# A change to a kernel

A Trainium2 kernel in raw Bass. Each change is traced through the code before it is run; then its result is given, and at the end why.

## The inputs

From the reference program:

~~~python
kernel_name = 'mk_metaformer_d1_conv_nchw1024_d4a4d3'
~~~

The reference program's inputs, by name, type and shape:

~~~text
x: float32 [1, 1024, 64, 64]
L0_conv_log_A: float32 [64]
L0_conv_dt_w: float32 [1, 64]
L0_conv_dt_b: float32 [1]
L0_conv_ln_w: float32 [64, 64]
L0_conv_ln_b: float32 [64, 64]
L0_ffn_in_proj_w: float32 [4096, 1024]
L0_ffn_conv1d_w: float32 [2048, 1, 4]
L0_ffn_conv1d_bias: float32 [2048]
L0_ffn_x_proj_w: float32 [96, 2048]
L0_ffn_dt_proj_w: float32 [2048, 64]
L0_ffn_dt_proj_bias: float32 [2048]
L0_ffn_A_log: float32 [2048, 16]
L0_ffn_D: float32 [2048]
L0_ffn_conv1d_b_w: float32 [2048, 1, 4]
L0_ffn_conv1d_b_bias: float32 [2048]
L0_ffn_x_proj_b_w: float32 [96, 2048]
L0_ffn_dt_proj_b_w: float32 [2048, 64]
L0_ffn_dt_proj_b_bias: float32 [2048]
L0_ffn_A_b_log: float32 [2048, 16]
L0_ffn_D_b: float32 [2048]
L0_ffn_out_proj_w: float32 [1024, 2048]
~~~

## The kernel

This version passes the check below. Parts that the changes do not touch are left out, as marked.

~~~python
from contextlib import ExitStack
import concourse.bass as bass
from concourse import mybir
F32 = mybir.dt.float32
ALU = mybir.AluOpType
ACT = mybir.ActivationFunctionType
P = 128
C = 1024
HW = 4096
ROW = 64
NT = HW // P
KT = C // P
DI = 2048
DB = DI // P
NS = 16
R = 64
XO = R + 2 * NS
T = 512
NCH = HW // T
TB = T // P
TAPS = 4
HALO = TAPS - 1
# ... lines 23 to 31 stand in the diff
LOAD = 16
def ds(start, n):
    return bass.ds(start, n)
def hold(eng, sem, value, passed):
    eng.wait_ge(sem, value)
    eng.sem_inc(passed, 1)
class Scope:
# ... lines 39 to 48 left out
    def sb(self, name, shape):
        return self.stack.enter_context(self.nc.sbuf_tensor(f"{self.stage}_{name}", shape, F32))
    def ps(self, name, shape):
        return self.stack.enter_context(self.nc.psum_tensor(f"{self.stage}_{name}", shape, F32))
    def sem(self, name):
        self.sems.append(self.nc.alloc_semaphore(f"{self.stage}_{name}"))
        return self.sems[-1]
    def block(self):
        return self.stack.enter_context(self.nc.Block())
def stage_channel_norm(nc, passed, xn, ident, mean_w, mean_ps, x_d):
    NX = 3
    FULL, LEFT = NT // NX, NT % NX
    with Scope(nc, "n1") as sc:
        xin = sc.sb("xin", [P, NX, KT, P])
        zero = sc.sb("zero", [P, 512])
        stats = sc.sb("stats", [P, NX, 2, 6])
        mv = sc.sb("mv", [P, NX, 2])
# ... lines 66 to 73 left out
        block = sc.block()
        @block.gpsimd
        def _(pool):
            nc.gpsimd.memset(ident[:], 0.0).then_inc(const_ready, 1)
            pool.wait_ge(const_ready, 1)
            nc.gpsimd.affine_select(out=ident[:], in_=ident[:], compare_op=ALU.not_equal, fill=1.0, base=0,
                                    pattern=[[-1, P]], channel_multiplier=1).then_inc(const_ready, 1)
            nc.gpsimd.memset(mean_w[:], 1.0 / HW).then_inc(const_ready, 1)
            nc.gpsimd.memset(zero[:], 0.0).then_inc(const_ready, 1)
        @block.sync
        def _(sp):
            for i in range(NX):
                sp.dma_start(xin[:, i], x_v[:, :, i * P:(i + 1) * P]).then_inc(x_loaded[i], LOAD)
            def reload(j, i):
                sp.wait_ge(transposed, j * NX + i + 1)
                sp.dma_start(xin[:, i], x_v[:, :, ds(j * (NX * P) + (NX + i) * P, P)]).then_inc(x_loaded[i], LOAD)
            with sp.Fori(0, FULL - 1) as j:
                for i in range(NX):
                    reload(j, i)
            for i in range(LEFT):
                reload(FULL - 1, i)
        @block.tensor
        def _(pe):
# ... lines 97 to 122 left out
        def _(dve):
# ... lines 124 to 149 left out
        def _(act):
            def root(j, i):
                act.wait_ge(var_ready, j * NX + i + 1)
                nc.scalar.activation(std[:, i:i + 1], mv[:, i, 1:2], ACT.Sqrt).then_inc(std_ready, 1)
            with act.Fori(0, FULL) as j:
                for i in range(NX):
                    root(j, i)
            for i in range(LEFT):
                root(FULL, i)
def stage_pixel_variance(nc, xn, mean_w, mean_ps, rstd2):
    with Scope(nc, "n2") as sc:
        sq = sc.sb("sq", [P, 2, C])
        zero = sc.sb("zero", [P, 512])
# ... lines 163 to 165 left out
        block = sc.block()
        @block.gpsimd
        def _(pool):
            nc.gpsimd.memset(zero[:], 0.0).then_inc(zero_ready, 1)
        @block.vector
        def _(dve):
            with dve.Fori(0, NT) as t:
                nc.vector.tensor_tensor(xn[:, ds(t * C, C)], xn[:, ds(t * C, C)], mean_ps[:],
                                        ALU.subtract).then_inc(centred, 1)
            dve.wait_ge(var_done, 1)
            nc.vector.tensor_scalar(rstd2[:], var_ps[:], EPS_HW, None, ALU.add).then_inc(chain, 1)
            dve.wait_ge(chain, 2)
            nc.vector.reciprocal(rstd2[:], rstd2[:]).then_inc(chain, 1)
        @block.scalar
        def _(act):
            with act.Fori(0, NT // 2) as j:
                for s in range(2):
                    act.wait_ge(zero_ready, 1)
                    act.wait_ge(summed, j * 2 + s + 1)
                    act.wait_ge(centred, j * 2 + s + 1)
                    nc.scalar.activation(sq[:, s], xn[:, ds(j * (2 * C) + s * C, C)], ACT.Square).then_inc(squared, 1)
            act.wait_ge(chain, 1)
            nc.scalar.activation(rstd2[:], rstd2[:], ACT.Sqrt).then_inc(chain, 1)
        @block.tensor
        def _(pe):
# ... lines 191 to 204 left out
def stage_channel_scan(nc, passed, xn, ident, rstd2, mv, x_d, lnw_d, lnb_d, dtw_d, dtb_d, loga_d):
    with Scope(nc, "n3") as sc:
# ... lines 207 to 209 left out
        mag = sc.sb("mag", [P, 2, C])
# ... lines 211 to 219 left out
        sp_done, decay_done, scan_done = sc.sem("sp_done"), sc.sem("decay_done"), sc.sem("scan_done")
        transposed, added, chain = sc.sem("transposed"), sc.sem("added"), sc.sem("chain")
        achain, setup = sc.sem("achain"), sc.sem("setup")
        x_v = x_d.rearrange("(k p) t -> p k t", p=P)
        block = sc.block()
        @block.sync
        def _(sp):
            for dst, src in ((lnw, lnw_d), (lnb, lnb_d), (aneg, loga_d), (dtw, dtw_d), (dtb, dtb_d)):
                sp.dma_start(dst[:], src).then_inc(par_loaded, LOAD)
            for s in range(2):
                sp.dma_start(xin[:, s], x_v[:, :, s * P:(s + 1) * P]).then_inc(x_loaded[s], LOAD)
            with sp.Fori(0, NT // 2 - 1) as j:
                for s in range(2):
                    sp.wait_ge(transposed, j * 2 + s + 1)
                    sp.dma_start(xin[:, s], x_v[:, :, ds(j * (2 * P) + (2 + s) * P, P)]).then_inc(x_loaded[s], LOAD)
        @block.gpsimd
        def _(pool):
            with pool.Fori(0, NT) as t:
                nc.gpsimd.tensor_tensor(xn[:, ds(t * C, C)], xn[:, ds(t * C, C)], rstd2[:],
                                        ALU.mult).then_inc(scaled, 1)
        @block.vector
        def _(dve):
# ... lines 242 to 302 left out
        def _(act):
# ... lines 304 to 310 left out
            with act.Fori(0, NT // 2) as j:
# ... lines 312 to 320 left out
                for s in range(2):
                    act.wait_ge(par_loaded, 5 * LOAD)
                    act.wait_ge(sp_done, j * 2 + s + 1)
                    act.wait_ge(scan_done, j * 2 + s + 1)
                    nc.scalar.activation(decay[:, s], sp_[:, s], ACT.Exp,
                                         scale=aneg[:, ds(j * 2 + s, 1)]).then_inc(decay_done, 1)
        @block.tensor
        def _(pe):
# ... lines 329 to 337 left out
            def transpose(j):
                for s in range(2):
                    pe.wait_ge(x_loaded[s], (j + 1) * LOAD)
                    pe.wait_ge(added, j * 2 + s + 1)
                    for k in range(KT):
                        last = nc.tensor.matmul(xt[:, s, k * P:(k + 1) * P], xin[:, s, k], ident[:], is_transpose=True,
                                                start=(k % 4 == 0), stop=(k % 4 == 3))
                    last.then_inc(transposed, 1)
            pe.wait_ge(setup, 4)
            dt_rows(0, False)
            with pe.Fori(0, NT // 2 - 1) as j:
# ... lines 349 to 355 stand in the diff
        hn_out, x_out = sc.sb("hn_out", [P, 2, C]), sc.sb("x_out", [P, 2, C])
        zero = sc.sb("zero", [P, DB * NS])
        hn_ps, x_ps = sc.ps("hn_ps", [P, 2, C]), sc.ps("x_ps", [P, 2, C])
        zero_ready, zero_stored = sc.sem("zero_ready"), sc.sem("zero_stored")
# ... lines 360 to 367 left out
        block = sc.block()
        @block.gpsimd
        def _(pool):
            nc.gpsimd.memset(zero[:], 0.0).then_inc(zero_ready, 1)
            with pool.Fori(0, NT // 2) as j:
                for s in range(2):
                    pool.wait_ge(x_t, j * 2 + s + 1)
                    nc.gpsimd.tensor_copy(xs[:, s], xn[:, ds(j * (2 * C) + s * C, C)]).then_inc(x_moved, 1)
        @block.vector
        def _(dve):
            dve.sem_inc(x_copied, 2)
            nc.vector.tensor_scalar(rstd[:], mv3[:, :, 1], EPS_T, None, ALU.add).then_inc(chain, 1)
            dve.wait_ge(chain, 2)
            nc.vector.reciprocal(rstd[:], rstd[:]).then_inc(chain, 1)
            dve.wait_ge(chain, 3)
            nc.vector.scalar_tensor_tensor(nmr[:], mv3[:, :, 0], -1.0, rstd[:], ALU.mult,
                                           ALU.mult).then_inc(stats_ready, 1)
            with dve.Fori(0, NT // 2) as j:
                for s in range(2):
                    dve.wait_ge(x_t, j * 2 + s + 3)
                    dve.wait_ge(x_stored[s], (j + 1) * LOAD)
                    nc.vector.tensor_copy(x_out[:, s], x_ps[:, s]).then_inc(x_copied, 1)
        @block.scalar
        def _(act):
# ... lines 392 to 394 left out
            with act.Fori(0, NT // 2) as j:
                for s in range(2):
                    act.wait_ge(stats_ready, 1)
                    act.wait_ge(hn_t, j * 2 + s + 1)
                    nc.scalar.activation(hn[:, s], xn[:, ds(j * (2 * C) + s * C, C)], ACT.Identity,
                                         bias=nmr[:, ds(j * 2 + s, 1)],
                                         scale=rstd[:, ds(j * 2 + s, 1)]).then_inc(normed, 1)
# ... lines 402 to 406 left out
        def _(pe):
            pe.sem_inc(hn_t, 2)
            pe.sem_inc(x_t, 2)
# ... lines 410 to 423 left out
        @block.sync
        def _(sp):
            for s in range(2):
                sp.sem_inc(hn_stored[s], LOAD)
                sp.sem_inc(x_stored[s], LOAD)
            sp.wait_ge(zero_ready, 1)
# ... lines 430 to 438 stand in the diff
                    sp.dma_start(x1_v[:, :, ds(j * (2 * P) + s * P, P)],
                                 x_out[:, s].rearrange("p (k t) -> p k t", t=P)).then_inc(x_stored[s], LOAD)
# ... lines 441 to 452 stand in the diff
        hn = sc.sb("hn", [P, KT, T])
        win = sc.sb("win", [P, 2, KT, P])
        diag = sc.sb("diag", [P, 2, TAPS, P])
        wx = sc.sb("wx", [P, 2, XO])
        convp = sc.sb("convp", [P, 2, TAPS + 1])
# ... lines 458 to 460 left out
        zero = sc.sb("zero", [P, T])
        proj = sc.sb("proj", [XO, T])
        bcast_b, bcast_c = sc.sb("bcast_b", [P, NS, T]), sc.sb("bcast_c", [P, NS, T])
# ... lines 464 to 470 stand in the diff
        delta, u, du, ud = (sc.sb(n, [P, 2, T]) for n in ("delta", "u", "du", "ud"))
        w = sc.sb("w", [P, NW, G, T])
        hc = sc.sb("hc", [P, NOUT, T])
        hs, hp = sc.sb("hs", [P, NP, T]), sc.sb("hp", [P, NP, T])
# ... lines 475 to 477 left out
        yT = sc.ps("yT", [P, TB, P])
        proj_ps = sc.ps("proj_ps", [P, T])
        misc = sc.ps("misc", [P, T])
        names = ("setup", "hn_loaded", "diag_done", "in_mm", "in_copied", "conv_mm", "xc_copied", "proj_mm",
                 "proj_closed", "proj_copied", "bc_stored", "dt_mm", "dt_read", "v_done", "abs_exp", "ln_done",
                 "aneg_step", "pre_step", "du_done", "ud_done", "exp_done", "w_done", "scan_done", "hc_done", "h_saved",
                 "h_saved_dve", "hc_used", "hp_done", "hp_used", "yT_copied", "stored", "passed")
        S = {n: sc.sem(n) for n in names}
        b_loaded, c_loaded = [sc.sem(f"b_loaded{g}") for g in range(NG)], [sc.sem(f"c_loaded{g}") for g in range(NG)]
# ... lines 487 to 493 stand in the diff
        def col(k):
            return t0(k) + HALO
# ... lines 496 to 505 stand in the diff
            prologue()
            with eng.Fori(0, DB // 2) as j:
                pair(eng, j, j, a=True, b=False)
            between()
            with eng.Fori(0, NCH - 1) as k:
                with eng.Fori(0, DB // 2 - 1) as j:
                    pair(eng, k * (DB // 2) + j, j, a=True, b=True, k=k)
                pair(eng, k * (DB // 2) + DB // 2 - 1, DB // 2 - 1, a=True, b=True, k=k, end=True)
            with eng.Fori(0, DB // 2 - 1) as j:
                pair(eng, (NCH - 1) * (DB // 2) + j, j, a=False, b=True, k=NCH - 1)
            pair(eng, NCH * (DB // 2) - 1, DB // 2 - 1, a=False, b=True, k=NCH - 1, end=True)
        def a_pair(m, b):
# ... lines 518 to 525 stand in the diff
        block = sc.block()
        @block.sync
        def _(sp):
            def load_win(s, db):
                sp.dma_start(win[:, s], win_d[ds(db, 1)].rearrange("o p k d -> (o p) k d")).then_inc(win_in[s], LOAD)
            def load_hn(k):
                sp.dma_start(hn[:], hnT_d.rearrange("(k p) t -> p k t", p=P)[:, :, ds(t0(k), T)]
                             ).then_inc(S["hn_loaded"], LOAD)
            def load_a(s, db, k, with_win=True):
                if first and with_win:
                    load_win(s, db)
                if first:
                    halo = x[:, s, T:T + HALO]
                    sp.dma_start(halo, x_pad_d[ds(db * P, P), ds(col(k) + T, HALO)]).then_inc(a_in[s], LOAD)
                else:
                    sp.dma_start(x[:, s], x_pad_d[ds(db * P, P), ds(t0(k), T + HALO)]).then_inc(a_in[s], LOAD)
                sp.dma_start(wx[:, s], wx_d[ds(db, 1)].rearrange("o p k -> (o p) k")).then_inc(a_in[s], LOAD)
                sp.dma_start(convp[:, s], convp_d[ds(db, 1)].rearrange("o p k -> (o p) k")).then_inc(a_in[s], LOAD)
            def load_p(s, u_, db):
                sp.dma_start(wdt[:, s], wdt_d[ds(db, 1)].rearrange("o p k -> (o p) k")).then_inc(p_in[s], LOAD)
                sp.dma_start(par[:, s], par_d[ds(db, 1)].rearrange("o p k -> (o p) k")).then_inc(p_in[s], LOAD)
# ... lines 547 to 553 stand in the diff
                hold(sp, S["proj_copied"], k + 1, S["passed"])
                sp.dma_start(bc_d[ds(k, 1)].rearrange("o n t -> (o n) t"), proj[R:XO, :]).then_inc(S["bc_stored"], LOAD)
                hold(sp, S["bc_stored"], k * LOAD + LOAD, S["passed"])
                for c, g in ((0, 0), (0, 1), (1, 0), (0, 2), (1, 1), (0, 3), (1, 2), (1, 3)):
                    if hn_chunk is not None and (c, g) == (0, 2):
                        load_hn(hn_chunk)
# ... lines 560 to 567 stand in the diff
            def pair(eng, m, j, a, b, k=None, end=False, more=True):
                n = stores[a, b]
                ma = a_pair(m, b)
                ka = 0 if not b else k + 1
                start = base[a, b] + (m * (2 * n) if b and a or not b else (m - (NCH - 1) * (DB // 2)) * (2 * n))
# ... lines 573 to 576 left out
                for s in range(2):
                    db = j * 2 + s
                    ua, ub = ma * 2 + s, m * 2 + s
# ... lines 580 to 584 left out
                    if b:
                        hold(sp, S["yT_copied"], ub + 1, S["passed"])
                        sp.dma_start(yT_d[ds(ub, 1)].rearrange("o p t d -> (o p) t d"),
                                     y_out[:, 1 - s]).then_inc(S["stored"], LOAD)
                    if a:
                        if first:
                            hold(sp, S["in_copied"], ua + 3, S["passed"])
                            sp.dma_start(x_pad_d[ds(db * P, P), ds(col(ka), T)],
                                         x[:, s, x_at:x_at + T]).then_inc(S["stored"], LOAD)
# ... lines 594 to 596 left out
                    if a:
                        hold(sp, S["xc_copied"], ua + 3, S["passed"])
                        sp.dma_start(xc_d[ds(ua, 1)].rearrange("o p k -> (o p) k"),
                                     xc_out[:, s]).then_inc(S["stored"], LOAD)
                    if a and b and end and s == 1:
                        broadcast(k + 1, ub)
                    if b:
                        if not first:
# ... lines 605 to 619 stand in the diff
                    if nxt2:
                        load_b(s, ub + 2, db2)
            def between():
                for s in range(2):
                    load_p(s, s, s)
                for s in range(2):
                    load_b(s, s, s)
                broadcast(0, hn_chunk=1 if first else 0)
                for s in range(2):
                    load_a(s, s, 1)
# ... lines 630 to 648 left out
            sp.dma_start(yT_d[NCH * DB], y_out[:, 1]).then_inc(S["stored"], LOAD)
            hold(sp, S["stored"], all_stores * LOAD + LOAD, S["passed"])
        @block.tensor
        def _(pe):
            def dt_matmul(s, loads):
                pe.wait_ge(p_in[s], loads)
                nc.tensor.matmul(misc[:], wdt[:, s], proj[0:R, :], start=True, stop=True).then_inc(S["dt_mm"], 1)
            def in_proj(s, ma, m, chunk_loads, i0, i1, bank=misc[:]):
                if i0 == 0:
                    pe.wait_ge(win_in[s], (ma + 1 if first else m + 1) * LOAD)
                    pe.wait_ge(S["hn_loaded"], chunk_loads)
                for i in range(i0, i1):
                    last = nc.tensor.matmul(bank, win[:, s, i], hn[:, i], start=(i == 0), stop=(i == KT - 1))
# ... lines 662 to 668 stand in the diff
                    pe.wait_ge(a_in[s], (ma + 1) * (NA * LOAD))
                for i in range(TAPS):
                    last = nc.tensor.matmul(bank, diag[:, s, i], x[:, s, tap_at[i]:tap_at[i] + T], start=(i == 0),
                                            stop=(i == TAPS - 1))
                last.then_inc(S["conv_mm"], 1)
# ... lines 674 to 682 left out
            def pair(eng, m, j, a, b, k=None, end=False):
# ... lines 684 to 695 left out
                for s in range(2):
                    ua, ub = ma * 2 + s, m * 2 + s
                    nxt = a or not (end and s == 1)
                    late = a and end and s == 1
# ... lines 700 to 703 left out
                    for n in range(NS):
# ... lines 705 to 740 left out
                        if n in VN:
                            i = VN.index(n)
                            pe.wait_ge(S["hc_done"], m * (2 * NV) + s * NV + i + 4)
                            if i == 0:
                                pe.wait_ge(S["yT_copied"], ub + 1)
# ... lines 746 to 750 left out
                        if n in POOL_AT:
                            i = POOL_AT.index(n)
                            pe.wait_ge(S["hp_done"], m * (2 * NP) + s * NP + i + 1 + NP)
# ... lines 754 to 757 left out
                            last.then_inc(S["hp_used"], 1)
            def between():
                close_projection()
                pe.wait_ge(S["proj_copied"], 1)
                dt_matmul(0, NPL * LOAD)
                open_projection()
            def prologue():
# ... lines 765 to 771 stand in the diff
        @block.scalar
        def _(act):
            def dt_read(s, b_p1):
                act.wait_ge(S["dt_mm"], b_p1)
                nc.scalar.activation(v[:], misc[:], ACT.Identity, bias=par[:, s, 0:1]).then_inc(S["dt_read"], 1)
            def softplus_tail(s, b_p1, step):
                if step == 0:
                    act.wait_ge(S["v_done"], b_p1)
                    nc.scalar.activation(mag[:], v[:], ACT.Abs, bias=par[:, s, 0:1]).then_inc(S["abs_exp"], 1)
                    nc.scalar.activation(aneg[:, s], par[:, s, 1:1 + NS], ACT.Exp).then_inc(S["aneg_step"], 1)
                elif step == 1:
                    nc.scalar.activation(v[:], v[:], ACT.Relu, bias=par[:, s, 0:1]).then_inc(S["abs_exp"], 1)
                    act.wait_ge(S["abs_exp"], b_p1 * 3 - 1)
                    nc.scalar.activation(mag[:], mag[:], ACT.Exp, scale=-1.0).then_inc(S["abs_exp"], 1)
                    act.wait_ge(S["aneg_step"], b_p1 * 2 - 1)
                    nc.scalar.mul(aneg[:, s], aneg[:, s], -1.0).then_inc(S["aneg_step"], 1)
# ... lines 788 to 793 stand in the diff
                    act.wait_ge(a_in[s], (ma + 1) * (NA * LOAD))
                    out = x[:, s, x_at:x_at + T]
                else:
                    act.wait_ge(b_in[s], (m + 1) * (NB * LOAD))
                    out = z_out[:, s]
                nc.scalar.activation(out, bank, ACT.Copy).then_inc(S["in_copied"], 1)
            def xc_copy(s, ma, bank=misc[:]):
                act.wait_ge(a_in[s], (ma + 1) * (NA * LOAD))
                act.wait_ge(S["conv_mm"], ma * 2 + s + 3)
                nc.scalar.activation(xc_out[:, s], bank, ACT.Identity,
                                     bias=convp[:, s, TAPS:TAPS + 1]).then_inc(S["xc_copied"], 1)
            def proj_copy(chunk):
                act.wait_ge(S["proj_closed"], chunk + 1)
                nc.scalar.activation(proj[:], proj_ps[0:XO, :], ACT.Copy).then_inc(S["proj_copied"], 1)
            def yT_copy(s, b):
                act.wait_ge(S["hp_used"], b * NP + NP)
                nc.scalar.activation(y_out[:, s], yT[:], ACT.Copy).then_inc(S["yT_copied"], 1)
            def pair(eng, m, j, a, b, k=None, end=False):
# ... lines 812 to 817 stand in the diff
                        xc_copy(s, ma, da[:, s])
                    return
                for s in range(2):
# ... lines 821 to 827 stand in the diff
                            act.wait_ge(S["pre_step"], m * 4 + s * 2 + 2)
                            act.wait_ge(S["aneg_step"], m * 4 + s * 2 + 2)
# ... lines 830 to 851 stand in the diff
                            in_copy(1, ma, m)
                        if a and not end and n == 14:
                            xc_copy(s, ma)
                        if late and n == 0:
                            xc_copy(0, ma)
                        if late and n == 4:
# ... lines 858 to 860 left out
            def between():
                proj_copy(0)
                act.wait_ge(p_in[0], NPL * LOAD)
                dt_read(0, 1)
                for step in range(3):
                    softplus_tail(0, 1, step)
# ... lines 867 to 967 stand in the diff
                        dve.wait_ge(c_loaded[n // G], k * LOAD + LOAD)
                        dve.wait_ge(S["scan_done"], m * 32 + p + 1 + SCR)
                        dve.wait_ge(S["hc_used"], m * (2 * NV) + i + 1)
# ... lines 971 to 998 stand in the diff
    with Scope(nc, "out") as sc:
        wout = sc.sb("wout", [P, KT, DB, P])
# ... lines 1001 to 1005 left out
        zero, one, minus = sc.sb("zero", [P, T]), sc.sb("one", [P, T]), sc.sb("minus", [P, T])
# ... lines 1007 to 1013 left out
        block = sc.block()
        def chunks(eng, prepare, project, ahead=0):
            def step(c, g, q):
                q2 = q + ahead
                if q2 < KT:
                    prepare(c + 1, 1 - g, q2)
                elif not (isinstance(c, int) and c + 2 == NCH):
                    prepare(c + 2, g, q2 - KT)
                project(c, g, q)
            for q in range(KT):
                prepare(0, 0, q)
            for q in range(ahead):
                prepare(1, 1, q)
            with eng.Fori(0, NCH // 2 - 1) as i:
                for g in range(2):
                    for q in range(KT):
                        step(i * 2 + g, g, q)
            for q in range(KT):
                step(NCH - 2, 0, q)
            for q in range(KT):
                project(NCH - 1, 1, q)
        @block.sync
        def _(sp):
# ... lines 1037 to 1059 left out
        def _(pool):
            nc.gpsimd.memset(zero[:], 0.0).then_inc(const_ready, 1)
            nc.gpsimd.memset(one[:], 1.0).then_inc(const_ready, 1)
            nc.gpsimd.memset(minus[:], -1.0).then_inc(const_ready, 1)
            def prepare(c, g, q):
                for s in range(2):
                    pool.wait_ge(y_loaded[s], c * (KT * 3 * LOAD) + (q + 1) * 3 * LOAD)
                    nc.gpsimd.tensor_tensor(yf[:, s], yf[:, s], yb[:, s], ALU.add).then_inc(summed, 1)
            chunks(pool, prepare, lambda c, g, q: None)
        @block.scalar
        def _(act):
            def prepare(c, g, q):
                for s in range(2):
                    act.wait_ge(y_loaded[s], c * (KT * 3 * LOAD) + (q + 1) * 3 * LOAD)
                    nc.scalar.activation(sz[:, s], z[:, s], ACT.Silu).then_inc(silu_done, 1)
            chunks(act, prepare, lambda c, g, q: None)
        @block.tensor
        def _(pe):
# ... lines 1078 to 1097 left out
        def _(dve):
# ... lines 1099 to 1108 left out
            def project(c, g, q):
# ... lines 1110 to 1119 left out
                nc.vector.copy_predicated(o[:, s], test[:, s].bitcast(u32), zero[:]).then_inc(o_step, 1)
# ... lines 1121 to 1127 left out
                nc.vector.tensor_tensor(o[:, s], o[:, s], x1[:, s], ALU.add).then_inc(o_done, 1)
            chunks(dve, prepare, project)
def metaformer(nc, x, dt_w, dt_b, log_a, ln_w, ln_b, winx, winz, wout, wx, wdt, convp, par, skip, out):
    def scratch(name, shape):
        return nc.dram_tensor(name, shape, F32).ap()
    hnT, x1T = scratch("hnT", (C, HW)), scratch("x1T", (C, HW))
# ... lines 1134 to 1140 stand in the diff
        passed = top.sem("passed")
        with Scope(nc, "norm") as sc:
            xn = sc.sb("xn", [P, NT * C])
            mv = sc.sb("mv", [P, NT * 2])
            mean_w = sc.sb("mean_w", [P, P])
            rstd2 = sc.sb("rstd2", [P, C])
            with Scope(nc, "mean") as ms:
                mean_ps = ms.ps("mean_ps", [P, C])
# ... lines 1149 to 1159 stand in the diff
    import concourse.bacc as bacc
    from concourse.bass_utils import run_bass_kernel_spmd
# ... lines 1162 to 1188 left out
    both = {n: [ap[f"{n}0"], ap[f"{n}1"]] for n in ("wx", "wdt", "convp", "par", "skip")}
# ... lines 1190 to 1193 left out
~~~

## The check

Each version is built for the chip and then run in the instruction-level simulator with its race detector on. The run must end, and the outputs must be finite and agree with the reference within bounds. A version can fail by a data race, a semaphore race, a deadlock, NaN or inf, wrong values, a read of memory that it has not written, or a refusal by the build. The simulator fills memory that was never written with NaN and refuses most reads of bytes that still belong to an earlier tile.

## Change 1, to the kernel above

~~~diff
--- before.py
+++ after.py
@@ -23,9 +23,10 @@
 G = 4
 NG = NS // G
 NOUT = 6
-VN = [n for n in range(NS) if n % G]
-PN = [n for n in range(NS) if n % G == 0]
+PN = [0, 3, 6, 9]
+VN = [n for n in range(NS) if n not in PN]
 NV, NP = len(VN), len(PN)
+NACT = 14
 NW = 4
 EPS_C, EPS_HW, EPS_T = 1e-6, 1e-5, 1e-5
 FMAX = 3.4028234663852886e38
@@ -349,7 +350,7 @@
                 dt_rows(j + 1, True)
                 transpose(j)
             transpose(NT // 2 - 1)
-def stage_token_norm(nc, xn, ident, mv, hnT_d, x1T_d, x_pad_d, state_ds):
+def stage_token_norm(nc, xn, ident, mv, hnT_d, x1T_d, x_pad_d):
     with Scope(nc, "n4") as sc:
         rstd, nmr = sc.sb("rstd", [P, NT]), sc.sb("nmr", [P, NT])
         hn, xs = sc.sb("hn", [P, 2, C]), sc.sb("xs", [P, 2, C])
@@ -430,9 +431,6 @@
             for side in (0, HALO + HW):
                 sp.dma_start(x_pad_d[:, side:side + HALO].rearrange("(b p) t -> p b t", p=P),
                              zero[:, 0:DB * HALO].rearrange("p (b t) -> p b t", t=HALO)).then_inc(zero_stored, LOAD)
-            for state_d in state_ds:
-                sp.dma_start(state_d[0:DB].rearrange("u p n -> p u n"),
-                             zero[:].rearrange("p (u n) -> p u n", n=NS)).then_inc(zero_stored, LOAD)
             with sp.Fori(0, NT // 2) as j:
                 for s in range(2):
                     sp.wait_ge(x_copied, j * 2 + s + 3)
@@ -441,12 +439,12 @@
                     sp.wait_ge(hn_copied, j * 2 + s + 3)
                     sp.dma_start(hn_v[:, :, ds(j * (2 * P) + s * P, P)],
                                  hn_out[:, s].rearrange("p (k t) -> p k t", t=P)).then_inc(hn_stored[s], LOAD)
-            sp.wait_ge(zero_stored, 4 * LOAD)
+            sp.wait_ge(zero_stored, 2 * LOAD)
             for s in range(2):
                 sp.wait_ge(x_stored[s], (NT // 2 + 1) * LOAD)
                 sp.wait_ge(hn_stored[s], (NT // 2 + 1) * LOAD)
 def stage_scan(nc, rev, ident, hnT_d, win_d, wx_d, wdt_d, convp_d, par_d, skip_d,
-               x_pad_d, xc_d, z_d, bc_d, state_d, yT_d):
+               x_pad_d, xc_d, z_d, bc_d, yT_d):
     name = "bwd" if rev else "fwd"
     first = rev
     with Scope(nc, name) as sc:
@@ -464,7 +462,7 @@
         par, skip = sc.sb("par", [P, 2, 1 + NS]), sc.sb("skip", [P, 2, 1])
         wdt = sc.sb("wdt", [R, 2, P])
         xc = sc.sb("xc", [P, 2, T])
-        state_in, state_out = sc.sb("state_in", [P, 2, NS]), sc.sb("state_out", [P, 2, NS])
+        state = sc.sb("state", [P, DB * NS])
         aneg = sc.sb("aneg", [P, 2, NS])
         v = sc.sb("v", [P, T])
         mag = sc.sb("mag", [P, T])
@@ -487,7 +485,7 @@
         a_in, p_in, b_in, win_in = ([sc.sem(f"{n}{s}") for s in range(2)] for n in ("a_in", "p_in", "b_in", "win_in"))
         NA = 3
         NPL = 3
-        NB = 2
+        NB = 1
         SCR = 4 * NW - 3
         def t0(k):
             return (NCH - 1) * T - k * T if rev else k * T
@@ -496,10 +494,12 @@
         def flip(ap):
             return ap[:, ::-1] if rev else ap
         last_col = 0 if rev else T - 1
+        def state_at(j, s, n, count=1):
+            return state[:, ds(j * (2 * NS) + s * NS + n, count)]
         def h_slot(s, n):
             if n in PN:
                 return hs[:, PN.index(n)]
-            return h[:, (s * NV + VN.index(n)) % 3]
+            return h[:, VN.index(n) % 3]
         x_at = 0 if rev else HALO
         tap_at = [HALO - k if rev else k for k in range(TAPS)]
         def chunks(eng, pair, between, prologue):
@@ -518,8 +518,8 @@
             return m + DB // 2 if b else m
         LATE = 5
         IN, IN2, CONV, PROJ = 2, 7, 9, 15
-        POOL_AT = [5, 9, 13, 15]
-        stores = {(True, False): (2 if first else 1), (True, True): 4, (False, True): (2 if first else 3)}
+        POOL_AT = [5, 9, 10, 15]
+        stores = {(True, False): (2 if first else 1), (True, True): 3, (False, True): (1 if first else 2)}
         base = {(True, False): 0, (True, True): DB * stores[True, False],
                 (False, True): DB * stores[True, False] + DB * (NCH - 1) * stores[True, True]}
         all_stores = base[False, True] + DB * stores[False, True]
@@ -547,7 +547,6 @@
                 sp.dma_start(xc[:, s], xc_d[ds(u_, 1)].rearrange("o p k -> (o p) k")).then_inc(p_in[s], LOAD)
             def load_b(s, u_, db):
                 sp.dma_start(skip[:, s], skip_d[ds(db, 1)].rearrange("o p k -> (o p) k")).then_inc(b_in[s], LOAD)
-                sp.dma_start(state_in[:, s], state_d[ds(u_, 1)].rearrange("o p k -> (o p) k")).then_inc(b_in[s], LOAD)
                 if not first:
                     load_win(s, db)
             def broadcast(k, ub=None, hn_chunk=None):
@@ -560,8 +559,9 @@
                     if ub is not None and c == 0:
                         hold(sp, S["w_done"], ub * NS + g * G + G, S["passed"])
                     elif ub is not None:
-                        hold(sp, S["hc_done"], ub * NV + (g + 1) * (G - 1) + 3, S["passed"])
-                        hold(sp, S["hp_done"], ub * NP + g + 1 + NP, S["passed"])
+                        in_v, in_p = (sum(n < (g + 1) * G for n in ns) for ns in (VN, PN))
+                        hold(sp, S["hc_done"], ub * NV + in_v + 3, S["passed"])
+                        hold(sp, S["hp_done"], ub * NP + in_p + NP, S["passed"])
                     dst, sem = ((bcast_b, b_loaded), (bcast_c, c_loaded))[c]
                     src = bc_d[ds(k, 1)][:, c * NS + g * G:c * NS + (g + 1) * G].rearrange("o n t -> (o n) t")
                     sp.dma_start(dst[:, g * G:(g + 1) * G], src.partition_broadcast(P)).then_inc(sem[g], LOAD)
@@ -605,15 +605,11 @@
                             hold(sp, S["in_copied"], ub + 3, S["passed"])
                             sp.dma_start(z_d[ds(db * P, P), ds(t0(k), T)],
                                          z_out[:, s]).then_inc(S["stored"], LOAD)
-                        hold(sp, S["h_saved"], m * 26 + s * 13 + 26, S["passed"])
-                        hold(sp, S["h_saved_dve"], m * 6 + s * 3 + 6, S["passed"])
-                        sp.dma_start(state_d[ds(ub + DB, 1)].rearrange("o p k -> (o p) k"),
-                                     state_out[:, s]).then_inc(S["stored"], LOAD)
                     hold(sp, S["stored"], start * LOAD + (s + 1) * n * LOAD, S["passed"])
                     if a:
                         hold(sp, S["proj_mm"], ua + 1, S["passed"])
                     if b:
-                        hold(sp, S["exp_done"], ub * NS + NS, S["passed"])
+                        hold(sp, S["exp_done"], ub * NS + (2 * NS + 1), S["passed"])
                         hold(sp, S["ud_done"], ub + 2, S["passed"])
                     if nxt2 and a and (more or not end):
                         load_a(s, db2, ka + 1 if end else ka)
@@ -662,7 +658,7 @@
                 if i1 == KT:
                     last.then_inc(S["in_mm"], 1)
             def convolution(s, ma, bank=misc[:]):
-                pe.wait_ge(S["diag_done"], ma * 2 + s + 1)
+                pe.wait_ge(S["diag_done"], ma * (2 * TAPS) + s * TAPS + TAPS)
                 if first:
                     pe.wait_ge(S["in_copied"], ma * 2 + s + 3)
                 else:
@@ -765,7 +761,7 @@
                 pe.sem_inc(S["hc_used"], NOUT)
                 pe.sem_inc(S["hp_used"], NP)
                 pe.sem_inc(S["conv_mm"], 2)
-                pe.wait_ge(S["setup"], 2)
+                pe.wait_ge(S["setup"], 3)
                 open_projection()
             chunks(pe, pair, between, prologue)
             close_projection()
@@ -788,6 +784,14 @@
                 elif step == 2:
                     act.wait_ge(S["abs_exp"], b_p1 * 3)
                     nc.scalar.activation(mag[:], mag[:], ACT.Ln, bias=1.0).then_inc(S["ln_done"], 1)
+            def diagonal(s, ma, tap):
+                if tap == 0:
+                    act.wait_ge(a_in[s], (ma + 1) * (NA * LOAD))
+                    act.wait_ge(S["conv_mm"], ma * 2 + s + 1)
+                nc.scalar.activation(diag[:, s, tap], ident[:], ACT.Copy,
+                                     scale=convp[:, s, tap:tap + 1]).then_inc(S["diag_done"], 1)
+                nc.scalar.activation(diag[:, s, tap + 1], ident[:], ACT.Copy,
+                                     scale=convp[:, s, tap + 1:tap + 2]).then_inc(S["diag_done"], 1)
             def in_copy(s, ma, m, bank=misc[:]):
                 act.wait_ge(S["in_mm"], (ma if first else m) * 2 + s + 1)
                 if first:
@@ -812,6 +816,8 @@
                 ma = a_pair(m, b)
                 if not b:
                     for s in range(2):
+                        diagonal(s, ma, 0)
+                        diagonal(s, ma, 2)
                         if first:
                             in_copy(s, ma, m, h[:, s])
                     for s in range(2):
@@ -821,7 +827,8 @@
                     nxt = a or not (end and s == 1)
                     late = a and end and s == 1
                     with_in = a or not first
-                    ln_steps = (LATE + 5, LATE + 6, LATE + 7) if late else (5, 6, 9)
+                    read_at = LATE + 3 if late else 1
+                    ln_steps = (LATE + 5, LATE + 6, LATE + 7) if late else (6, 7, 9)
                     for n in range(NS):
                         act.wait_ge(S["scan_done"], m * 32 + (s * 16 + n - 1 + SCR))
                         if n == 0:
@@ -830,22 +837,23 @@
                             act.wait_ge(b_in[s], (m + 1) * (NB * LOAD))
                         nc.scalar.activation(da[:, n % 2], delta[:, s], ACT.Exp,
                                              scale=aneg[:, s, n:n + 1]).then_inc(S["exp_done"], 1)
-                        if n >= 3:
-                            q = n - 3
-                            if q in VN:
-                                act.wait_ge(S["hc_done"], m * (2 * NV) + s * NV + VN.index(q) + 4)
-                            nc.scalar.activation(state_out[:, s, q:q + 1], h_slot(s, q)[:, last_col:last_col + 1],
+                        if n >= 2:
+                            nc.scalar.activation(state_at(j, s, n - 2), h_slot(s, n - 2)[:, last_col:last_col + 1],
                                                  ACT.Copy).then_inc(S["h_saved"], 1)
                         if n == 2:
                             yT_copy(1 - s, m * 2 + s)
-                        if n == 12:
+                        if n == 5:
                             nc.scalar.activation(ud[:, s], u[:, s], ACT.Copy,
                                                  scale=skip[:, s]).then_inc(S["ud_done"], 1)
-                        if nxt and n == ln_steps[0] - 2:
+                        if nxt and n == read_at:
                             act.wait_ge(p_in[1 - s], (m + s) * (NPL * LOAD) + NPL * LOAD)
                             dt_read(1 - s, m * 2 + s + 2)
                         if nxt and n in ln_steps:
                             softplus_tail(1 - s, m * 2 + s + 2, ln_steps.index(n))
+                        if a and n in (3, 4) and not (end and s == 1):
+                            diagonal(s, ma, (n - 3) * 2)
+                        if a and end and s == 0 and n in (11, 12):
+                            diagonal(1, ma, (n - 11) * 2)
                         if with_in and not (end and s == 1) and n == (8 if end else 10):
                             in_copy(s, ma, m)
                         if with_in and end and s == 0 and n == 13:
@@ -867,101 +875,114 @@
             def prologue():
                 act.sem_inc(S["in_copied"], 2)
                 act.sem_inc(S["xc_copied"], 2)
-                act.sem_inc(S["h_saved"], 13)
+                act.sem_inc(S["exp_done"], NS + 1)
+                act.sem_inc(S["h_saved"], NACT)
+                nc.scalar.preload_act_table_set("natural_log_exp_and_others")
                 act.sem_inc(S["ud_done"], 1)
-                act.wait_ge(S["setup"], 2)
+                act.wait_ge(S["setup"], 3)
             chunks(act, pair, between, prologue)
             act.wait_ge(S["stored"], all_stores * LOAD)
             yT_copy(1, NCH * DB)
         @block.gpsimd
         def _(pool):
-            def diagonal(s, ma):
-                pool.wait_ge(a_in[s], (ma + 1) * (NA * LOAD))
-                pool.wait_ge(S["conv_mm"], ma * 2 + s + 1)
-                nc.gpsimd.tensor_tensor(diag[:, s], ident[:].unsqueeze(1).to_broadcast([P, TAPS, P]),
-                                        convp[:, s, 0:TAPS].unsqueeze(2).to_broadcast([P, TAPS, P]),
-                                        ALU.mult).then_inc(S["diag_done"], 1)
+            def clip_v(b):
+                hold(pool, S["dt_read"], b + 1, S["passed"])
+                nc.gpsimd.tensor_scalar(v[:], v[:], 1e-5, 1.0, ALU.max, ALU.min).then_inc(S["v_done"], 1)
+            def scan_input(s, b, p_loads):
+                pool.wait_ge(S["ln_done"], b + 1)
+                pool.wait_ge(S["abs_exp"], b * 3 + 3)
+                pool.wait_ge(S["exp_done"], b * NS + 1)
+                nc.gpsimd.tensor_tensor(delta[:, s], v[:], mag[:], ALU.add).then_inc(S["pre_step"], 1)
+                pool.wait_ge(p_in[s], p_loads)
+                hold(pool, S["ud_done"], b, S["passed"])
+                nc.gpsimd.tensor_scalar(u[:, s], xc[:, s], 10.0, -10.0, ALU.min, ALU.max).then_inc(S["pre_step"], 1)
+                pool.wait_ge(S["pre_step"], b * 2 + 2)
+                nc.gpsimd.tensor_tensor(du[:, s], delta[:, s], u[:, s], ALU.mult).then_inc(S["du_done"], 1)
+            def weigh_b(s, b, g, chunk, single=False):
+                pool.wait_ge(S["du_done"], b + 1)
+                pool.wait_ge(b_loaded[g], chunk * LOAD + LOAD)
+                pool.wait_ge(S["scan_done"], b * NS + (g * G + G - NW * G + SCR))
+                if single:
+                    for i in range(G):
+                        nc.gpsimd.tensor_tensor(w[:, g, i], du[:, s], bcast_b[:, g * G + i],
+                                                ALU.mult).then_inc(S["w_done"], 1)
+                else:
+                    nc.gpsimd.tensor_tensor(w[:, g], du[:, s].unsqueeze(1).to_broadcast([P, G, T]),
+                                            bcast_b[:, g * G:(g + 1) * G], ALU.mult).then_inc(S["w_done"], G)
+            def weigh_c(b, i, chunk):
+                n = PN[i]
+                pool.wait_ge(c_loaded[n // G], chunk * LOAD + LOAD)
+                pool.wait_ge(S["scan_done"], b * NS + (n + 1 + SCR))
+                pool.wait_ge(S["hp_used"], b * NP + i + 1)
+                nc.gpsimd.tensor_tensor(hp[:, i], hs[:, i], bcast_c[:, n], ALU.mult).then_inc(S["hp_done"], 1)
+            def pair(eng, m, j, a, b, k=None, end=False):
+                if not b:
+                    return
+                for s in range(2):
+                    ub = m * 2 + s
+                    nxt = a or not (end and s == 1)
+                    late = a and end and s == 1
+                    k2 = k + 1 if late else k
+                    p_loads = (m + s) * (NPL * LOAD) + NPL * LOAD
+                    weigh_b(s, ub, 2, k)
+                    weigh_c(ub, 0, k)
+                    if nxt and not late:
+                        clip_v(ub + 1)
+                    weigh_b(s, ub, 3, k)
+                    weigh_c(ub, 1, k)
+                    weigh_c(ub, 2, k)
+                    if late:
+                        clip_v(ub + 1)
+                        weigh_c(ub, 3, k)
+                    if nxt:
+                        scan_input(1 - s, ub + 1, p_loads)
+                        weigh_b(1 - s, ub + 1, 0, k2, single=late)
+                    if not late:
+                        weigh_c(ub, 3, k)
+                    if nxt:
+                        weigh_b(1 - s, ub + 1, 1, k2)
+            def between():
+                clip_v(0)
+                scan_input(0, 0, NPL * LOAD)
+                weigh_b(0, 0, 0, 0, single=True)
+                weigh_b(0, 0, 1, 0)
+            def prologue():
+                pool.sem_inc(S["hp_done"], NP)
+                nc.gpsimd.memset(zero[:], 0.0).then_inc(S["setup"], 1)
+                nc.gpsimd.memset(state[:], 0.0).then_inc(S["setup"], 1)
+            chunks(pool, pair, between, prologue)
+        @block.vector
+        def _(dve):
+            def saved(b, n):
+                if n < NACT:
+                    dve.wait_ge(S["h_saved"], b * NACT + (n + 1 + NACT))
+                else:
+                    dve.wait_ge(S["h_saved_dve"], b * (NS - NACT) + (n - NACT + 1 + NS - NACT))
+            def slot_free(b, n):
+                if n in PN:
+                    dve.wait_ge(S["hp_done"], b * NP + (PN.index(n) + 1))
+                    saved(b - 1, n)
+                    return
+                i = VN.index(n)
+                dve.wait_ge(S["hc_done"], b * NV + i + 1)
+                if i >= 3:
+                    saved(b, VN[i - 3])
+                else:
+                    saved(b - 1, VN[i - 3])
             def pair(eng, m, j, a, b, k=None, end=False):
                 ma = a_pair(m, b)
                 for s in range(2):
                     if not b:
-                        diagonal(s, ma)
                         continue
-                    pool.wait_ge(S["pre_step"], m * 4 + s * 2 + 2)
-                    nc.gpsimd.tensor_tensor(du[:, s], delta[:, s], u[:, s], ALU.mult).then_inc(S["du_done"], 1)
-                    pool.wait_ge(S["du_done"], m * 2 + s + 1)
-                    for g in range(NG):
-                        slot = (s * NG + g) % NW
-                        pool.wait_ge(b_loaded[g], k * LOAD + LOAD)
-                        pool.wait_ge(S["scan_done"], m * 32 + (s * 16 + g * G + G) - NW * G + SCR)
-                        if g == 0:
-                            for i in range(G):
-                                nc.gpsimd.tensor_tensor(w[:, slot, i], du[:, s], bcast_b[:, i],
-                                                        ALU.mult).then_inc(S["w_done"], 1)
-                        else:
-                            nc.gpsimd.tensor_tensor(w[:, slot], du[:, s].unsqueeze(1).to_broadcast([P, G, T]),
-                                                    bcast_b[:, g * G:(g + 1) * G], ALU.mult).then_inc(S["w_done"], G)
-                        if a and g == 0:
-                            diagonal(s, ma)
-                        if g:
-                            weigh(k, m, s, g - 1)
-                    weigh(k, m, s, NG - 1)
-            def weigh(k, m, s, i):
-                n = PN[i]
-                pool.wait_ge(c_loaded[n // G], k * LOAD + LOAD)
-                pool.wait_ge(S["scan_done"], m * 32 + (s * NS + n + 1) + SCR)
-                pool.wait_ge(S["hp_used"], m * (2 * NP) + (s * NP + i) + 1)
-                nc.gpsimd.tensor_tensor(hp[:, i], hs[:, i], bcast_c[:, n], ALU.mult).then_inc(S["hp_done"], 1)
-            pool.sem_inc(S["hp_done"], NP)
-            nc.gpsimd.memset(zero[:], 0.0).then_inc(S["setup"], 1)
-            with pool.Fori(0, DB // 2) as j:
-                pair(pool, j, j, a=True, b=False)
-            with pool.Fori(0, NCH - 1) as k:
-                with pool.Fori(0, DB // 2) as j:
-                    pair(pool, k * (DB // 2) + j, j, a=True, b=True, k=k)
-            with pool.Fori(0, DB // 2) as j:
-                pair(pool, (NCH - 1) * (DB // 2) + j, j, a=False, b=True, k=NCH - 1)
-        @block.vector
-        def _(dve):
-            def clip_step(b_p1):
-                dve.wait_ge(S["dt_read"], b_p1)
-                nc.vector.tensor_scalar(v[:], v[:], 1e-5, 1.0, ALU.max, ALU.min).then_inc(S["v_done"], 1)
-            def delta_step(s, b_p1):
-                dve.wait_ge(S["ln_done"], b_p1)
-                dve.wait_ge(S["abs_exp"], b_p1 * 3)
-                nc.vector.tensor_tensor(delta[:, s], v[:], mag[:], ALU.add).then_inc(S["pre_step"], 1)
-                nc.vector.tensor_scalar(u[:, s], xc[:, s], 10.0, -10.0, ALU.min, ALU.max).then_inc(S["pre_step"], 1)
-            def slot_free(m, s, n):
-                if n in PN:
-                    i = PN.index(n)
-                    dve.wait_ge(S["hp_done"], m * (2 * NP) + (s * NP + i) + 1)
-                    dve.wait_ge(S["h_saved"], m * 26 + (s - 1) * 13 + n + 1 + 13)
-                    return
-                i = VN.index(n)
-                dve.wait_ge(S["hc_done"], m * (2 * NV) + s * NV + i + 1)
-                if i >= 3:
-                    dve.wait_ge(S["h_saved"], m * 26 + s * 13 + VN[i - 3] + 1 + 13)
-                else:
-                    dve.wait_ge(S["h_saved_dve"], m * 6 + (s - 1) * 3 + i + 1 + 3)
-            def pair(eng, m, j, a, b, k=None, end=False):
-                ma = a_pair(m, b)
-                for s in range(2):
-                    if not b:
-                        continue
-                    nxt = a or not (end and s == 1)
-                    late = a and end and s == 1
-                    clip_at, delta_at = 3 + (LATE - 1 if late else 0), LATE + 8 if late else 10
                     def scan(n):
                         p = s * NS + n
-                        dve.wait_ge(S["exp_done"], m * 32 + p + 1)
+                        dve.wait_ge(S["exp_done"], m * 32 + (p + 1 + NS + 1))
                         if n < G or n % G == 0:
                             dve.wait_ge(S["w_done"], m * 32 + (s * 16 + (n + 1 if n < G else n + G)))
-                        if n == 0:
-                            dve.wait_ge(b_in[s], (m + 1) * (NB * LOAD))
-                        slot_free(m, s, n)
+                        slot_free(m * 2 + s, n)
                         nc.vector.tensor_tensor_scan(flip(h_slot(s, n)), flip(da[:, n % 2]),
-                                                     flip(w[:, (s * NG + n // G) % NW, n % G]),
-                                                     state_in[:, s, n:n + 1], ALU.mult,
+                                                     flip(w[:, n // G, n % G]),
+                                                     state_at(j, s, n), ALU.mult,
                                                      ALU.add).then_inc(S["scan_done"], 1)
                     def weigh(n):
                         p, i = s * NS + n, s * NV + VN.index(n)
@@ -971,28 +992,19 @@
                         nc.vector.tensor_tensor(hc[:, i % NOUT], h_slot(s, n), bcast_c[:, n],
                                                 ALU.mult).then_inc(S["hc_done"], 1)
                     for n in range(NS):
-                        if n == delta_at and nxt:
-                            dve.wait_ge(p_in[1 - s], (m + s) * (NPL * LOAD) + NPL * LOAD)
-                            dve.wait_ge(S["ud_done"], m * 2 + s + 1)
-                            delta_step(1 - s, m * 2 + s + 2)
                         scan(n)
                         if n - 1 in VN:
                             weigh(n - 1)
-                        if n == clip_at and nxt:
-                            clip_step(m * 2 + s + 2)
                     weigh(NS - 1)
-                    for n in range(NS - 3, NS):
-                        nc.vector.tensor_copy(state_out[:, s, n:n + 1],
-                                              h_slot(s, n)[:, last_col:last_col + 1]
+                    for n in range(NACT, NS):
+                        nc.vector.tensor_copy(state_at(j, s, n), h_slot(s, n)[:, last_col:last_col + 1]
                                               ).then_inc(S["h_saved_dve"], 1)
             def between():
-                dve.wait_ge(p_in[0], NPL * LOAD)
-                clip_step(1)
-                delta_step(0, 1)
+                dve.wait_ge(S["setup"], 3)
             def prologue():
                 dve.sem_inc(S["scan_done"], SCR)
                 dve.sem_inc(S["hc_done"], 3)
-                dve.sem_inc(S["h_saved_dve"], 3)
+                dve.sem_inc(S["h_saved_dve"], NS - NACT)
                 nc.vector.memset(yT[:], 0.0).then_inc(S["setup"], 1)
             chunks(dve, pair, between, prologue)
 def stage_out(nc, passed, ident, yf_d, yb_d, z_d, wout_d, x1T_d, out_d):
@@ -1134,7 +1146,6 @@
     x_pad, z = scratch("x_pad", (DI, HALO + HW + HALO)), scratch("z", (DI, HW))
     xc = scratch("xc", (NCH * DB, P, T))
     bc = scratch("bc", (NCH, 2 * NS, T))
-    states = [scratch(f"state{d}", ((NCH + 1) * DB, P, NS)) for d in range(2)]
     yT = [scratch(f"yT{d}", (NCH * DB + 1, P, TB, P)) for d in range(2)]
     with Scope(nc, "all") as top:
         ident = top.sb("ident", [P, P])
@@ -1149,11 +1160,11 @@
                 stage_channel_norm(nc, passed, xn, ident, mean_w, mean_ps, x)
                 stage_pixel_variance(nc, xn, mean_w, mean_ps, rstd2)
             stage_channel_scan(nc, passed, xn, ident, rstd2, mv, x, ln_w, ln_b, dt_w, dt_b, log_a)
-            stage_token_norm(nc, xn, ident, mv, hnT, x1T, x_pad, states)
+            stage_token_norm(nc, xn, ident, mv, hnT, x1T, x_pad)
         for rev in (True, False):
             d = int(rev)
             stage_scan(nc, rev, ident, hnT, winx if rev else winz, wx[d], wdt[d], convp[d], par[d], skip[d], x_pad, xc, z, bc,
-                       states[d], yT[d])
+                       yT[d])
         stage_out(nc, passed, ident, yT[0], yT[1], z, wout, x1T, out)
 def kernel(**inputs):
     import numpy as np
~~~

### Trace

1. Hunks in order.
- Constants: PN = [0,3,6,9], VN = [1,2,4,5,7,8,10..15], NV = 12, NP = 4, NACT = 14.
- stage_token_norm: state zero stores go; `zero_stored` wait 4 to 2 loads.
- stage_scan: `state_in`/`state_out` become SBUF `state` [P, 256]; NB = 1; `state_at`; `h_slot` index; POOL_AT; `stores`.
- SP: state load and store go; broadcast holds use `in_v`, `in_p`; `exp_done` hold offset.
- PE: `diag_done` counts 4 per unit; `setup` wait 3.
- ACT: `diagonal` moves here; state save at n-2 without the `hc_done` wait; `ud` at n = 5; `read_at`; presets; `preload_act_table_set`.
- Pool: takes `clip_v`, `scan_input`; new order; memset of `state`; uses `chunks`.
- DVE: new `saved`, `slot_free`; scan seeds from `state_at`; tail copies n = 14, 15.
- Top level: `states` scratch goes.

2. Counts. Two pad stores remain, so `2 * LOAD` fits. `stores` drops by one on every b path, matching the removed DMA. `load_b` keeps the skip DMA (`load_win` counts on `win_in`), so NB = 1. `setup` gets three increments: pool zero, pool state, DVE yT. DVE's `between` waits 3, so `state` is zeroed before scan(0). `h_slot` is unchanged in value since 12 % 3 = 0.

3. `exp_done` preset 17. DVE scan p waits m*32+p+18, that is p+1 real. SP: ub*16+33 is ub*16+16 real, as before. `scan_input(b)` waits b*16+1, real 16(b-1): all Exps of unit b-2, the last readers of `delta[:, s]`. Consistent.

4. State slots. `state_at(j,s,n)` = j*32+s*16+n, largest 255. ACT's save of q = n-2 follows `wait_ge(scan_done, m*32+(s*16+n-1+SCR))`, real count s*16+n-1, so scans 0..n-2 are done; that covers the read of `h_slot` and scan(q)'s read of the seed. The dropped `hc_done` wait separated two reads; whether `h` is PSUM is in lines left out (`in_copy(s, ma, m, h[:, s])` passes it as a bank). If so, ACT's copy of slot q overlaps DVE's weigh(q), which is issued after scan(q+1): save q waits only for scan q. For n = 3, save of q = 1 can run together with weigh(1), both reading `h[:, 0]`. The Trainium skill page "PSUM — Partial Sum Buffer" states that ScalarE and VectorE reads of one bank and quadrant collide. The bank count supports PSUM: yT, proj_ps, misc take 3 banks, `da` 2 and `h` 3 make 8, and `bank=` receives `h[:, s]` as the source that the matmul wrote in the a-only phase.

5. Is the overlap closed otherwise? DVE order: scan(1), scan(2), weigh(1). ACT at n = 3: wait real scan_done ≥ 2 (scans 0, 1), Exp(3), then `activation(state_at(j,s,1), h_slot(s,1)[...])`. weigh(1) waits `c_loaded`, `scan_done`, `hc_used`; none is `h_saved`. The old code had `act.wait_ge(S["hc_done"], ... VN.index(q) + 4)`, which with preset 3 meant weigh(q) finished. That wait protects no data hazard, as both accesses read; its only purpose is bank exclusion. It is removed with nothing in its place. The two reads of the `h` bank of slot q are unordered on every unit, for q in VN below 14, first at m = 0, s = 0, q = 1.

6. Slot reuse. `slot_free` for i ≥ 3 waits `hc_done` b*12+i+1 (real: weigh i-3 done) and `saved(b, VN[i-3])` = b*14+q+15, real q+1 saves. For n = 5 (i = 3) q = 1, saved at ACT n = 3. For n = 15, i = 11, q = 12, saved at ACT n = 14, which needs scans to 12. No cycle. For i < 3: VN[-3..-1] = 13, 14, 15 of b-1: 13 gives (b-1)*14+28, equal to the preset 14 at b = 0; 14 gives 2b+1, 15 gives 2b+2 against preset 2. For PN: `saved(b-1,n)` = 14b+n+1 ≤ 14 at b = 0. All met.

7. DVE tail copies of n = 14, 15 read `h` after weigh(15), which waited on scan_done for scan 15; the read is covered. The seed's next reader comes 16 units later, after waits on `h_saved` and `h_saved_dve` that exceed these counts.

8. `h_saved_dve` wait 2b+1 and `diag_done`, `abs_exp`, `pre_step` each have one incrementing engine now. `pre_step`: pool increments twice per unit; `wait_ge(pre_step, b*2+2)` precedes du. `setup` waits ask for the full 3. No ambiguous wait appears.

9. `clip_v(b)`: holds `dt_read` b+1, rewrites v. ACT's `dt_read` of v for unit b+1 at n = 1 of unit b must follow pool's read of v in `scan_input(b)`: ACT waits `pre_step` m*4+s*2+2 at n = 0. Covered. `mag` Abs write is covered by the same wait.

10. `scan_input(b)`: u write needs `ud_done` ≥ b with preset 1, real b-1 copies: units 0..b-2, the last reader of `u[:, s]`. `du[:, s]` was read by pool two units earlier, with waits on `du_done` and scans between. ACT's `ud` write at n = 5 versus PE's read of `ud` from unit b-2: PE lines are left out; yT_copy at n = 2 waits `hp_used` for unit b-1 complete, which lies later in PE order.

11. `weigh_b(b,g)`: waits real scans b*16+4g-12, that is group g of unit b-1 finished. `w_done` order stays 0,1,2,3 per unit, 16 each. Deadlock test in unit ub: weigh_b 2, weigh_c 0 (scan 0), clip_v (ACT n = 1, PE dt matmul left out), weigh_b 3, weigh_c 1 (scan 3), weigh_c 2 (scan 6), scan_input (Ln at ACT n = 9, scans to 7), weigh_b next 0 (scans to 3), weigh_c 3 (scan 9). Each producer is free of later pool work. Late path: clip_v waits ACT n = 8, Abs at n = 10 waits `v_done`, weigh_c 3 needs scan 9, `b_loaded` needs w_done of this unit, all issued. The chain closes.

12. Broadcast holds: g = 0: in_v 2, in_p 2; g = 1: 5, 3; g = 2: 8, 4; g = 3: 12, 4. These equal the readers of the `bcast_c` groups up to and including g. In the late path weigh_c 3 precedes the `b_loaded` wait; `hp_done` 3 needed before load (0,3) is met by weigh_c 2.

13. POOL_AT i = 2 at PE n = 10 waits weigh_c 2, early enough. `diagonal`: four increments per unit, PE waits 8ma+4s+4; slot order is s = 0 then 1, also for end (n = 3,4 then 11,12). `conv_mm` wait ma*2+s+1 with preset 2 guards the old diag reads. ACT Copy with a pointer scale already fits `ud`'s form; `ident` is SBUF. PE's convolution position CONV = 9 follows ACT n = 4; the end-case positions are left out.

14. `preload_act_table_set` is a builder call; the Trainium skill does not say whether it exists, though the set name holds exp and ln. Pool operands v, mag, delta, u, xc are all SBUF.

15. Weighing. Counts, presets and wait cycles close. The one open fault is step 5: the ACT read of a PSUM `h` bank and DVE's weigh read of the same bank lost their only ordering, on the first b unit. The declaration of `h` is unseen, but its use as `bank` and the removed wait point to PSUM. The forecast is a PSUM bank conflict reported as a data race.

Verdict before the run: it fails with a data race (chance of passing: 30 in 100).

### Result

The version failed with a data race.

~~~text
PsumBankConflict: PSUM bank conflict (core 0): DVE READ(bwd_h) and the earlier Activation READ(bwd_h) both use PSUM bank 2, partitions 0-31, and nothing orders them: the earlier instruction is Activation instruction #372 and engine DVE is only synchronized with Activation instructions through #368.
Prior Instruction I-3771 : ACT Activation out=[dt.float32@bwd_state_set:R[Activation_tmp_3769][[256, 128], [1, 1]]] in=[dt.float32@bwd_h_set:[[1536, 128], [1, 1]], 0, 1, 0] func=ActivationFunctionType.Copy  update:S[bwd_h_saved]++1
Current Instruction I-5818 : DVE TensorTensor wait:S[bwd_hc_used]>=R[DVE_tmp_5815] out=[dt.float32@bwd_hc_set:[[3072, 128], [1, 512]]] in=[dt.float32@bwd_h_set:[[1536, 128], [1, 512]], dt.float32@bwd_bcast_c_set+512:[[8192, 128], [1, 512]]] op=AluOpType.mult  update:S[bwd_hc_done]++1
~~~

## Trying a fix

Step 5 found this fault. Activation I-3771 is the save of `q = 1` from `h[:, 0]`; DVE I-5818 is `weigh(1)`, as `bcast_c` offset 512 shows. Both use bank 2, and DVE's knowledge of Activation ends at #368, before #372.

~~~diff
--- before.py
+++ after.py
@@ -839,4 +839,6 @@
                                              scale=aneg[:, s, n:n + 1]).then_inc(S["exp_done"], 1)
                         if n >= 2:
+                            if n - 2 in VN:
+                                act.wait_ge(S["hc_done"], m * (2 * NV) + s * NV + VN.index(n - 2) + 4)
                             nc.scalar.activation(state_at(j, s, n - 2), h_slot(s, n - 2)[:, last_col:last_col + 1],
                                                  ACT.Copy).then_inc(S["h_saved"], 1)
~~~

With the preset of 3, the count means `weigh(n - 2)` has finished, so each save follows that read, and `slot_free` already holds the next scan of the slot behind the save. The new risk is a cycle: `weigh(n - 2)` follows `scan(n - 1)`, which needs only `Exp(n - 1)` and earlier saves, so none shows in the printed lines. PE lines left out and races hidden behind the first stop keep the odds moderate. Chance of passing: 72 in 100.

The patched version passed the check.

The pass confirms that the restored wait closes the conflict and that the run ends; the patched version was not run on a chip. It cures the fault: the `VN` slots lie in `h`, while the `PN` slots lie in `hs`, which is in SBUF. It gives up the overlap of ACT's later work with `weigh(n - 2)`, while the save stays at `n - 2`. The forecast's "needs only `Exp(n - 1)` and earlier saves" is false: `scan(n - 1)` also waits in `slot_free` on `hc_done` or `hp_done` and, for some `n`, on `w_done`.

## Why change 1 failed

The rule comes from the message and from the Trainium skill, "PSUM — Partial Sum Buffer": ScalarE and VectorE on one bank and quadrant at the same time collide, reads against reads included. In the passing kernel `act.wait_ge(S["hc_done"], ... VN.index(q) + 4)` put the save after the weigh. Change 1 dropped that wait, and nothing else orders the two reads. A chip can be harmed where the two reads overlap in time: that page reports an error status and mostly wrong data for colliding readers.

The trace in hindsight. The forecast of the trace was right, and for the real cause; steps 4 and 5 decided it. That `h` is PSUM was inferred there from its use as `bank` and a count of banks, since its declaration is left out; the message settles it. Steps 10, 11 and 13 rested on left-out PE lines, and step 14 left `preload_act_table_set` open, which the build accepted. The pass of the patched version showed no second fault behind the first.

Step 2's "`h_slot` is unchanged in value" is false as written: it holds only for dropping the `s * NV` term, since the new `PN` and `VN` move slots (n = 3 goes from `h[:, 2]` to `hs[:, 1]`). This did not bear on the fault.

To carry over. When a change drops a wait between accesses of two different engines, check whether both touch the same PSUM bank and quadrant. If they do, one of the two must still be ordered after the other's completion, even when both only read and no data passes between them.
